# A change to a kernel

A Trainium2 kernel in raw Bass. Each change is traced through the code before it is run; then its result is given, and at the end why.

## The inputs

The reference program's inputs, by name, type and shape:

~~~text
x: float32 [64, 64, 1024]
cond_512: float32 [64, 128]
L0_cond_weights: float32 [4, 64, 64, 3]
L0_cond_biases: float32 [4, 64]
L0_cond_mod_w: float32 [4, 64, 128]
L0_cond_mod_b: float32 [4, 64]
L0_attn_Lambda_ri: float32 [64, 2]
L0_attn_p_ri: float32 [64, 2]
L0_attn_q_ri: float32 [64, 2]
L0_attn_Vc_ri: float32 [64, 64, 2]
L0_attn_Ct_ri: float32 [1, 64, 2]
L0_attn_Bp: float32 [64, 1]
L0_attn_D: float32 [1]
L0_attn_log_step: float32 [1]
L0_cond2_weights: float32 [4, 64, 64, 3]
L0_cond2_biases: float32 [4, 64]
L0_cond2_mod_w: float32 [4, 64, 128]
L0_cond2_mod_b: float32 [4, 64]
L0_ffn_W_base: float32 [1024, 1024]
L0_ffn_b_base: float32 [1024]
L0_ffn_W_router: float32 [8, 1024]
L0_ffn_A: float32 [8, 16, 1024]
L0_ffn_B: float32 [8, 1024, 16]
~~~

## The kernel

This version passes the check below. Parts that the changes do not touch are left out, as marked.

~~~python
from contextlib import ExitStack
import numpy as np
import concourse.bass as bass
from concourse import mybir
F32 = mybir.dt.float32
FR = mybir.dt.float32r
I32 = mybir.dt.int32
U32 = mybir.dt.uint32
ALU = mybir.AluOpType
ACT = mybir.ActivationFunctionType
AX = mybir.AxisListType
B, C, L = 64, 64, 1024
P = 128
SD = 128
NL, KW = 4, 3
TILES = B // 2
LAST = 2 * TILES - 1
NS = 64
E, R = 8, 16
# ... lines 20 to 25 stand in the diff
SCALE = 1.0 / float(np.sqrt(C * KW ** 2))
EPS = 1e-8
LORA = 2.0
# ... lines 29 to 32 left out
BOTH = [sum(UP[i] * DOWN[j - i] for i in range(4) if 0 <= j - i < 4) for j in range(7)]
# ... lines 34 to 40 stand in the diff
HALF = (LOW, HIGH)
ALL = slice(0, P)
# ... lines 43 to 110 left out
def build(nc, d, out):
    with ExitStack() as ctx:
        def sb(name, shape, dt=F32, c=ctx):
            return c.enter_context(nc.sbuf_tensor(name, shape, dt))
        def sem(name):
            return ctx.enter_context(nc.semaphore(name))
        sh = Shared()
        sh.psum = [ctx.enter_context(nc.psum_tensor(f"psum{i}", [P, 2, 512], F32)) for i in range(4)]
        sh.kpad = nc.dram_tensor("kpad", [1, PAD + L], F32, kind="Internal").ap()
        sh.x1d = nc.dram_tensor("x1d", [TILES, P, 2, H], F32, kind="Internal").ap()
        sh.ident = sb("ident", [P, P])
        sh.m0f = sb("m0f", [P, 2, 2, P])
        sh.m0_h = sb("m0_h", [P, 2, 2, P], FR)
        sh.m0_l = sb("m0_l", [P, 2, 2, P], FR)
        sh.cm_h = sb("cm_h", [P, 2, NCM, P], FR)
        sh.cm_l = sb("cm_l", [P, 2, NCM, P], FR)
        sh.em1 = sb("em1", [P, 2, 2, P])
        sh.em2 = sb("em2", [P, 2, 2, C])
        sh.em3 = sb("em3", [P, 2, 3, C])
        sh.w3T = sb("w3T", [P, 2, KW, C])
# ... lines 131 to 143 stand in the diff
        sh.apad_h = sb("apad_h", [P, 2, B, 4], FR)
# ... lines 145 to 157 stand in the diff
        sh.pe_edge = sem("pe_edge")
        sh.edge_a, sh.edge_up, sh.edge_mid = sem("edge_a"), sem("edge_up"), sem("edge_mid")
        sh.edge_step = sem("edge_step")
        sh.edge_steps = 0
        sh.pool_step = sem("pool_step")
        sh.pool_steps = 0
        sh.apad_ready, sh.vfix_ready = sem("apad_ready"), sem("vfix_ready")
# ... lines 165 to 168 left out
def view(t, offset, *dims, rows=ALL):
    whole = t[rows, :]
    return bass.AP(tensor=whole.tensor, offset=whole.offset + offset, ap=[list(whole.ap[0])] + [list(x) for x in dims])
# ... lines 172 to 184 left out
        ins = nc.gpsimd.tensor_copy(sh.xe[to, :, s, k], xg[frm, :, s, i])
# ... lines 186 to 192 left out
        ins = nc.tensor.matmul(bank[:, 0:EB * 10], sh.m0f[:, e // 2, q, :], sh.xe[:, :, :, 2 * q:2 * q + 5],
                               start=q == 0, stop=q == 1)
# ... lines 195 to 198 left out
        ins = nc.tensor.matmul(bank[:, 0:EB * 8], sh.em1[:, e // 2, q, :], sh.ae[:, :, :, q:q + 4], start=q == 0, stop=q == 1)
# ... lines 200 to 203 left out
        ins = nc.tensor.matmul(bank[LOW, 0:EB * 12], sh.em2[:, e // 2, q, :],
                               view(flat4(sh.de), q, (18, EB), (11, 2), (1, 6)), start=q == 0, stop=q == 1)
# ... lines 206 to 209 left out
        ins = nc.tensor.matmul(bank[LOW, 0:EB * 4], sh.em3[:, e // 2, q, :], sh.ee[:, :, :, q:q + 2], start=q == 0, stop=q == 2)
# ... lines 211 to 215 left out
def edge_tab(sh, e, i, n, rows=ALL):
    g = EB * (e % 2)
    return sh.tabs[rows, e // 2, i, g:g + EB].unsqueeze(2).unsqueeze(3).to_broadcast([rows.stop - rows.start, EB, 2, n])
def edge_scale(nc, ve, sh, e, src):
# ... lines 220 to 224 left out
    nc.vector.tensor_scalar(sh.apadf[:, :, :], sh.tabs[:, e // 2, T_B1, g:g + EB].unsqueeze(2).to_broadcast([P, EB, 4]),
                            -1.0, None, ALU.mult)
# ... lines 227 to 232 stand in the diff
    edge_link(ve, sh, V.tensor_copy(sh.apadf[HIGH, :, 2], sh.ae[HIGH, :, 1, 4]))
    V.tensor_copy(sh.apad_h[:, c, g:g + EB, :], sh.apadf[:, :, :])
    edge_link(ve, sh, V.tensor_tensor(sh.ae[:, :, :, :], sh.ae[:, :, :, :], edge_tab(sh, e, T_B1, 5), ALU.add))
    V.memset(sh.ae[HIGH, :, 0, 0:1], 0.0)
    V.memset(sh.ae[LOW, :, 1, 4:5], 0.0).then_inc(sh.edge_a, 1)
    V.tensor_tensor(sh.apad_l[:, c, g:g + EB, :], sh.apadf[:, :, :], sh.apad_h[:, c, g:g + EB, :].bitcast(F32),
                    ALU.subtract).then_inc(sh.apad_ready, 1)
def edge_ve1(nc, ve, sh, e, bank):
    V = nc.vector
    ve.wait_ge(sh.pe_edge, 4 * e + 2)
    et = sh.et[:, :, :, 0:4]
# ... lines 244 to 250 left out
    for half, shift in ((LOW, 0), (HIGH, 1)):
        for src, odd in ((LOW, 0), (HIGH, 1)):
# ... lines 253 to 256 left out
    V = nc.vector
# ... lines 258 to 260 left out
    for half, odd in ((LOW, 0), (HIGH, 1)):
        ins = V.tensor_tensor(view(flat4(sh.ee), 1, (8, EB), (3, 2), (1, 3), rows=half), sh.et[LOW, :, :, odd:6:2],
                              edge_tab(sh, e, T_B3, 3, LOW), ALU.add)
    ins.then_inc(sh.edge_mid, 1)
def edge_ve3(nc, ve, sh, e, bank):
    V, c, g = nc.vector, e // 2, EB * (e % 2)
# ... lines 267 to 269 left out
    for half, odd in ((LOW, 1), (HIGH, 0)):
        ins = V.tensor_scalar(sh.vfix[half, c, g:g + EB, :], sh.et[LOW, :, :, odd], sh.vec[LOW, 1, c, 3:4], None, ALU.add)
    ins.then_inc(sh.vfix_ready, 1)
# ... lines 273 to 279 stand in the diff
        styT = sb("styT", [SD, B])
# ... lines 281 to 290 left out
        demt = sb("demt", [P, 2 * NL, B])
# ... lines 292 to 298 stand in the diff
        opp = roles[:, 0:16].rearrange("p (a b) -> p a b", a=2)
# ... lines 300 to 330 left out
        conv_in = sem("conv_in")
# ... lines 332 to 338 stand in the diff
# ... lines 339 to 363 left out
# ... lines 364 to 370 stand in the diff
        def tail(r):
            return view(kcol, 1 - r, (1, 2), (2, P))
        with nc.Block() as block:
            @block.sync
            def _(sp):
# ... lines 376 to 383 left out
# ... lines 384 to 391 stand in the diff
                sp.dma_start(sh.kpad[0:1, PAD:].rearrange("a (n m) -> (a n) m", n=8), kout[:, :]).then_inc(k_out, 16)
                sp.wait_ge(k_out, 32)
# ... lines 394 to 400 stand in the diff
                G.memset(zero[:, :], 0.0).then_inc(zero_set, 1)
                pool.wait_ge(zero_set, 1)
                G.memset(kcol[:, 0:1], 0.0).then_inc(kcol_pad, 1)
# ... lines 404 to 440 left out
# ... lines 441 to 448 stand in the diff
# ... lines 449 to 454 left out
                act.dma_start(sh.iota8[:, :], d["c_iota"]).then_inc(late_in, 16)
                act.wait_ge(conv_in, 32)
                A(m0_h[:, :, :, :], m0f[:, :, :, :], ACT.Copy).then_inc(mats_hi, 1)
# ... lines 458 to 466 stand in the diff
                act.wait_ge(kcol_ready, 1)
                A(toep_h[:, 0, :], kcol[:, 1:L + 1:2], ACT.Copy).then_inc(toep_hi, 1)
# ... lines 469 to 474 left out
            def _(pe):
# ... lines 476 to 530 left out
            def _(ve):
                V = nc.vector
                steps = [0]
                def link(ins):
                    steps[0] += 1
                    ins.then_inc(chain, 1)
                    ve.wait_ge(chain, steps[0])
# ... lines 538 to 548 left out
                for xr, xim, re, im, nim in XS:
                    V.scalar_tensor_tensor(out=re, in0=yv[:, :, 1], scalar=xim, in1=re, op0=ALU.mult, op1=ALU.add)
                    last = V.scalar_tensor_tensor(out=nim, in0=yv[:, :, 0], scalar=xim, in1=im, op0=ALU.mult,
# ... lines 552 to 592 left out
                for c in range(2):
                    last = V.scalar_tensor_tensor(out=den[:, c, :], in0=roots[:, c, :], scalar=rate, in1=tmp[:, c, :],
# ... lines 595 to 632 left out
                for c in range(2):
                    last = V.tensor_tensor(Y[10 + c], F[0][c], Y[8 + c], ALU.subtract)
# ... lines 635 to 653 left out
                bb = [vec[:, 1, :, l:l + 1].to_broadcast([P, 2, B]) for l in range(NL)]
                T = [tabs[:, :, i, :] for i in range(NTAB)]
# ... lines 656 to 678 left out
                def sum_up(tasks):
                    for r in range(KW):
                        for to, terms in tasks:
                            if r < len(terms):
# ... lines 683 to 685 left out
                                else:
                                    last = V.scalar_tensor_tensor(out=to, in0=w, scalar=f, in1=to, op0=ALU.mult,
# ... lines 688 to 703 left out
                V.tensor_tensor(xmid[:, :, :], xmid[:, :, :], T[T_B3], ALU.add).then_inc(beta_ready, 1)
                sum_up([(sh.em3[HALF[i % 2], :, i // 2, :],
                         [(w3T[HALF[i % 2], :, k, :], DOWN[i - k]) for k in range(KW) if 0 <= i - k < 4]) for i in range(6)])
                edge_scale(nc, ve, sh, 1, xgA[:, EB:B, :])
# ... lines 708 to 714 stand in the diff
# ... lines 715 to 719 left out
                V.tensor_tensor(tdif[:, 1, :], kcol[:, 2:L + 2:2], kcol[:, 1:L + 1:2], ALU.subtract).then_inc(tdif_ready, 1)
# ... lines 721 to 728 left out
# ... lines 729 to 735 stand in the diff
# ... lines 736 to 739 left out
    xs_h = sb("xs_h", [P, 2, H + 2], FR)
# ... lines 741 to 758 stand in the diff
    xo = sb("xo", [P, L])
    s_odd = xo[:, 0:3 * P].rearrange("p (j b c) -> p j b c", j=3, b=2)
    s_sum = xo[:, H:H + 3 * P].rearrange("p (j b c) -> p j b c", j=3, b=2)
# ... lines 762 to 768 left out
    hwT_h, hwT_l = s_h[:, 0, :], s_h[:, 1, :]
# ... lines 770 to 782 stand in the diff
    s4_tail, x1_tail = sem("s4_tail"), sem("x1_tail")
# ... lines 784 to 792 stand in the diff
# ... lines 793 to 795 left out
    def at(g, n=1, i=0):
        return n * g + i + 1
    def here(*tiles_):
        return all(not isinstance(g, int) or 0 <= g <= LAST for g in tiles_)
    def place(g, c):
        return (g // TILES, g % TILES) if isinstance(g, int) else (c, g - TILES * c)
    def one(t):
        return slice(t, t + 1) if isinstance(t, int) else bass.ds(t, 1)
    def batch(t, b):
        return slice(2 * t + b, 2 * t + b + 1) if isinstance(t, int) else bass.ds(t * 2 + b, 1)
    def batches(t):
        return slice(2 * t, 2 * t + 2) if isinstance(t, int) else bass.ds(t * 2, 2)
# ... lines 808 to 818 left out
    def turn_is(i, *which):
        return isinstance(i, int) and i in which
    def first(g, c):
        return here(g) and place(g, c)[0] == 0
    def second(g, c):
        return here(g) and place(g, c)[0] == 1
    def chunk(i, c):
        return 0 <= i < CHUNKS if isinstance(i, int) else c == 0
    with nc.Block() as block:
        @block.sync
        def _(sp):
            def body(i, c=None):
                if chunk(i, c):
                    if not isinstance(i, int) or i:
# ... lines 833 to 838 stand in the diff
# ... lines 839 to 841 left out
                if first(i - 1, c):
                    _, t = place(i - 1, c)
# ... lines 844 to 846 left out
                if second(i - 1, c):
                    _, t = place(i - 1, c)
# ... lines 849 to 855 left out
                if second(i - 2, c):
                    _, t = place(i - 2, c)
# ... lines 858 to 884 stand in the diff
                sp.wait_ge(x1_out, 32 * (TILES // 2 if g == 0 else TILES))
                sp.wait_ge(sh.edge_laid, 2 + g)
                for s in range(2):
                    for b in range(2):
                        src = x1d[16 * g:16 * g + 16, :, b, (H - 4) * s:(H - 4) * s + 4].rearrange("t p n -> p t n")
                        sp.dma_start(sh.xg[:, b:EB:2, 4 * s:4 * s + 4], src).then_inc(sh.edge_in, 16)
            iterations(sp, body)
            sp.wait_ge(out_done, 16 * TILES)
        @block.gpsimd
        def _(pool):
            G = nc.gpsimd
# ... lines 896 to 915 stand in the diff
        @block.scalar
        def _(act):
            A = nc.scalar.activation
            def tab(c, t, b, i):
                return tabs[:, c, i, batch(t, b)]
# ... lines 921 to 924 left out
            def composed1(g, c):
                c, t = place(g, c)
# ... lines 927 to 950 stand in the diff
                    .then_inc(u_hi, 1)
            def odd_times(g):
                A(s_odd.rearrange("m j b c -> m b j c"),
                  ps_x[:, :, :].rearrange("m b (j q c) -> m b j q c", q=2, c=C)[:, :, 0:3, 0, :], ACT.Copy).then_inc(odd_out, 1)
            def body(i, c=None):
                if here(i - 1):
# ... lines 957 to 972 stand in the diff
                    o = slice(i * CHUNK, (i + 1) * CHUNK) if isinstance(i, int) else bass.ds(i * CHUNK, CHUNK)
                    act.wait_ge(wst_in, 16 * (i + 1))
                    A(wt_h[:, o], wst[:, :], ACT.Copy).then_inc(w_hi, 1)
                if second(i - 1, c):
                    _, t = place(i - 1, c)
                    act.wait_ge(gate_step, GATE * t + 4)
                    A(gate[:, 1:2], gate[:, 0:1], ACT.Exp).then_inc(act_exp, 1)
                if here(i + 2):
                    composed1(i + 2, c)
            iterations(act, body)
        @block.vector
        def _(ve):
# ... lines 985 to 991 left out
            def composed1(g, c):
                c, t = place(g, c)
                ve.wait_ge(c1_hi, at(g))
                V.scalar_tensor_tensor(out=c1_l[:, :], in0=ps_step[:, 0:5 * C], scalar=tabp[:, c, 1, one(t)],
                                       in1=c1_h[:, :].bitcast(F32), op0=ALU.mult, op1=ALU.subtract).then_inc(c1_lo, 1)
# ... lines 997 to 1002 stand in the diff
                    if n < 2:
                        V.tensor_scalar(to, src[:, k0:k1 + 1:2, :], BOTH[j], None, ALU.mult).then_inc(blur, 1)
                    else:
                        ve.wait_ge(blur, at(g, NBLUR, n - 1))
# ... lines 1007 to 1029 stand in the diff
                    ins = V.tensor_scalar(view(whole, 0, (APW, 2), (H + 1, 2), (1, 2)),
                                          pad[:, c, batches(t), :].rearrange("p b (s n) -> p b s n", s=2).bitcast(F32),
                                          0.0, None, ALU.add)
# ... lines 1033 to 1039 stand in the diff
                if first(g, c):
                    ve.wait_ge(odd_out, at(g))
                V.tensor_tensor(u_l[:, :, :, :].rearrange("m k b c -> m b k c"),
                                ps_x[:, :, :].rearrange("m b (k c) -> m b k c", c=C),
                                u_h[:, :, :, :].rearrange("m k b c -> m b k c").bitcast(F32), ALU.subtract).then_inc(u_lo, 1)
            def even_and_odd(g):
# ... lines 1046 to 1055 stand in the diff
                V.tensor_tensor(xr[:, :, 3 * P:H], ps_tail.rearrange("p (q n) -> p q n", q=2), xr[:, :, 3 * P:H], ALU.add)\
# ... lines 1057 to 1105 left out
            def body(i, c=None):
                if here(i - 1):
                    turned(i - 1, c)
                if first(i - 1, c):
# ... lines 1110 to 1138 stand in the diff
                    edge_scale(nc, ve, sh, e, sh.xg[:, :, :])
# ... lines 1140 to 1150 left out
        def _(pe):
            def product(to, parts, first_, last):
                ins = None
                for n, (stat_h, stat_l, mov_h, mov_l) in enumerate(parts):
                    end = last and n == len(parts) - 1
                    nc.tensor.matmul(to, stat_h, mov_h, start=first_ and n == 0, stop=False, skip_group_check=True)
                    nc.tensor.matmul(to, stat_h, mov_l, start=False, stop=False, skip_group_check=True)
                    ins = nc.tensor.matmul(to, stat_l, mov_h, start=False, stop=end, skip_group_check=True)
# ... lines 1159 to 1166 stand in the diff
                c, _ = place(g, c)
# ... lines 1168 to 1172 left out
            def step2(g, c):
                c, _ = place(g, c)
                pe.wait_ge(c1_lo, at(g))
                for k in (2, 1, 0):
# ... lines 1177 to 1190 stand in the diff
                    for j in range(4):
                        ins = nc.tensor.transpose(ps_x[:, b, P * j:P * j + P], v3[:, b, P * j:P * j + P], ident[:, :])
                ins.then_inc(tr_done, 1)
# ... lines 1194 to 1200 stand in the diff
                pe.wait_ge(s_lo, at(g))
# ... lines 1202 to 1213 left out
            def body(i, c=None):
# ... lines 1215 to 1221 stand in the diff
                        pe.wait_ge(out_ready, 1)
                    else:
                        pe.wait_ge(x1_ready, i - 1)
                    edge_pe0(nc, pe, sh, e, ps_p)
                if turn_is(i, 31, 35):
# ... lines 1227 to 1229 left out
                    else:
                        pe.wait_ge(x1_ready, i - 1)
                    edge_pe2(nc, pe, sh, e, ps_p)
# ... lines 1233 to 1239 stand in the diff
                    edge_pe3(nc, pe, sh, 2 if turn_is(i, 31) else 3, ps_p)
# ... lines 1241 to 1254 left out
                if second(i - 1, c):
                    _, t = place(i - 1, c)
# ... lines 1257 to 1268 left out
                if here(i + 2):
                    if here(i + 1):
                        pe.wait_ge(blur, at(i + 1, NBLUR, NBLUR - 1))
                    step1(i + 2, c)
                if second(i - 1, c):
# ... lines 1274 to 1289 stand in the diff
        "L0_attn_p_ri", "L0_attn_q_ri", "L0_attn_Vc_ri", "L0_attn_Ct_ri", "L0_attn_Bp", "L0_attn_D",
# ... lines 1291 to 1309 left out
~~~

## The check

Each version is built for the chip and then run in the instruction-level simulator with its race detector on. The run must end, and the outputs must be finite and agree with the reference within bounds. A version can fail by a data race, a semaphore race, a deadlock, NaN or inf, wrong values, a read of memory that it has not written, or a refusal by the build. The simulator fills memory that was never written with NaN and refuses most reads of bytes that still belong to an earlier tile.

## Change 1, to the kernel above

~~~diff
--- before.py
+++ after.py
@@ -20,6 +20,7 @@
 ER = E * R
 KT = L // P
 H = L // 2
+Q = L // 4
 WCOLS = L + ER + E
 CHUNKS = 29
 CHUNK = KT * WCOLS // CHUNKS
@@ -34,7 +35,7 @@
 NCM = 2 * KW
 EB = 32
 APW = 516
-T_IN, T_S1, T_B1, T_S2, T_B2, T_S3, T_B3, T_S4, T_BETA, T_C0, T_C1, NTAB = range(12)
+T_IN, T_S1, T_B1, T_S2, T_B2, T_S3, T_B3, T_S4, T_BETA, T_BETA4, T_C0, T_C1, NTAB = range(13)
 GATE = 10
 NBLUR = 8
 LOW, HIGH = slice(0, C), slice(C, P)
@@ -131,13 +132,12 @@
         sh.tabs = sb("tabs", [P, 2, NTAB, B])
         sh.tabp = sb("tabp", [P, 2, 2, TILES])
         sh.vec = sb("vec", [P, 2, 2, NL])
-        sh.bt_h = sb("bt_h", [ER, L], FR)
-        sh.bt_l = sb("bt_l", [ER, L], FR)
-        sh.toep_h = sb("toep_h", [P, 3, H], FR)
-        sh.toep_l = sb("toep_l", [P, 3, H], FR)
+        lag = sb("lag", [P, 2, 3, H], FR)
+        sh.toep_h, sh.toep_l = lag[:, 0, :, :], lag[:, 1, :, :]
+        flat = lag[:, :, :, :].rearrange("p a b n -> p (a b n)")
+        sh.bt_h, sh.bt_l = flat[:, 0:L], flat[:, L:2 * L]
         sh.tail_h = sb("tail_h", [P, 2, 2, P], FR)
         sh.tail_l = sb("tail_l", [P, 2, 2, P], FR)
-        sh.bbase = sb("bbase", [P, L])
         sh.iota8 = sb("iota8", [P, E])
         sh.xin = sb("xin", [P, 2, H])
         sh.vfix = sb("vfix", [P, 2, B, 2])
@@ -145,13 +145,12 @@
         sh.apad_l = sb("apad_l", [P, 2, B, 4], FR)
         sh.xg = sb("xg", [P, EB, 8])
         sh.xe = sb("xe", [P, EB, 2, 7])
-        sh.ae = sb("ae", [P, EB, 2, 5])
         sh.apadf = sb("apadf", [P, EB, 4])
         sh.et = sb("et", [P, EB, 2, 6])
+        sh.ae = sh.et[:, :, :, 0:5]
         sh.de = sb("de", [P, EB, 2, 9])
         sh.ee = sb("ee", [P, EB, 2, 4])
         sh.xin_in = sem("xin_in")
-        sh.bbase_in = sem("bbase_in")
         sh.edge_pads = sem("edge_pads")
         sh.edge_in = sem("edge_in")
         sh.edge_scaled, sh.edge_laid = sem("edge_scaled"), sem("edge_laid")
@@ -227,6 +226,8 @@
 def edge_ve0(nc, ve, sh, e, bank):
     V, c, g = nc.vector, e // 2, EB * (e % 2)
     ve.wait_ge(sh.pe_edge, 4 * e + 1)
+    if e:
+        ve.wait_ge(sh.vfix_ready, e)
     edge_link(ve, sh, V.tensor_tensor(sh.ae[:, :, :, :], bank[:, 0:EB * 10].rearrange("p (b s n) -> p b s n", s=2, n=5),
                                       edge_tab(sh, e, T_S1, 5), ALU.mult))
     V.tensor_copy(sh.apadf[LOW, :, 1], sh.ae[LOW, :, 0, 0])
@@ -273,7 +274,7 @@
 def setup(nc, d, sb_, sem, sh):
     psum, ident, m0f, m0_h, m0_l, cm_h, cm_l = sh.psum, sh.ident, sh.m0f, sh.m0_h, sh.m0_l, sh.cm_h, sh.cm_l
     tabs, tabp, vec, w3T = sh.tabs, sh.tabp, sh.vec, sh.w3T
-    bt_h, bt_l, toep_h, toep_l = sh.bt_h, sh.bt_l, sh.toep_h, sh.toep_l
+    toep_h, toep_l = sh.toep_h, sh.toep_l
     with ExitStack() as ctx:
         def sb(name, shape, dt=F32):
             return sb_(name, shape, dt, ctx)
@@ -292,7 +293,6 @@
         dema = sb("dema", [P, 2 * NL, B])
         xmid = sb("xmid", [P, 2, B])
         xgA = sb("xgA", [P, B, 8])
-        bt = sb("bt", [ER, L])
         ssm = sb("ssm", [P, 3 * NS + 10])
         roots = sb("roots", [P, 4, 512])
         roles = sb("roles", [P, 16 + 2 * P + 16])
@@ -332,7 +332,6 @@
         roles_in = sem("roles_in")
         fold_in = sem("fold_in")
         ends_in = sem("ends_in")
-        bt_in = sem("bt_in")
         late_in = sem("late_in")
         pe_style = sem("pe_style")
         ssq_ready = sem("ssq_ready")
@@ -364,7 +363,6 @@
         tdif_ready = sem("tdif_ready")
         toep_hi, tail_hi = sem("toep_hi"), sem("tail_hi")
         mats_hi, mats_lo = sem("mats_hi"), sem("mats_lo")
-        bt_hi = sem("bt_hi")
         chain = sem("chain")
         def bank(i):
             return psum[i // 2][:, i % 2, :]
@@ -384,8 +382,6 @@
                 sp.dma_start(sh.em2[:, :, :, :].rearrange("p a b c -> p (a b c)"), d["em2"]).then_inc(fold_in, 16)
                 sp.dma_start(xgA[:, :, :].rearrange("p a b -> p (a b)"), d["x_ends"]).then_inc(ends_in, 16)
                 sp.dma_start(sh.xin[:, :, :], d["x_ph"][0]).then_inc(sh.xin_in, 16)
-                sp.dma_start(bt[:, :], d["ffn_B"]).then_inc(bt_in, 16)
-                sp.dma_start(sh.bbase[:, :], d["b_base"].broadcast_to([P, L])).then_inc(sh.bbase_in, 16)
                 sp.wait_ge(zero_set, 1)
                 sp.dma_start(sh.kpad[0:1, 0:PAD], zero[:, :]).then_inc(k_out, 16)
                 sp.wait_ge(k_ready, 2)
@@ -394,7 +390,6 @@
                 sp.dma_start(toep[:, :], bass.AP(tensor=sh.kpad.tensor, offset=PAD - 2 * (P - 1), ap=[[2, P], [1, L]]))\
                     .then_inc(toep_in, 16)
                 sp.wait_ge(toep_in, 16)
-                sp.wait_ge(sh.bbase_in, 16)
             @block.gpsimd
             def _(pool):
                 G = nc.gpsimd
@@ -441,8 +436,6 @@
                 edge_lay(nc, pool, sh, 1)
                 pool.wait_ge(sh.edge_laid, 2)
                 G.tensor_tensor(cm_l[:, 1, :, :], cmf[:, 1, :, :], cm_h[:, 1, :, :].bitcast(F32), ALU.subtract)
-                pool.wait_ge(bt_hi, 1)
-                G.tensor_tensor(bt_l[:, :], bt[:, :], bt_h[:, :].bitcast(F32), ALU.subtract)
             @block.scalar
             def _(act):
                 A = nc.scalar.activation
@@ -458,9 +451,6 @@
                 act.wait_ge(var_ready, 1)
                 A(dema[:, :, :], demt[:, :, :], ACT.Sqrt).then_inc(root_ready, 1)
                 A(cm_h[:, :, :, :], cmf[:, :, :, :], ACT.Copy).then_inc(mats_hi, 1)
-                act.wait_ge(bt_in, 16)
-                A(bt_h[:, :], bt[:, :], ACT.Copy, scale=LORA)
-                A(bt[:, :], bt[:, :], ACT.Copy, scale=LORA).then_inc(bt_hi, 1)
                 act.wait_ge(late_in, 48)
                 act.wait_ge(pe_toep, 1)
                 A(kcol[:, 1:L + 1].rearrange("p (a b) -> p a b", a=2), psum[0][:, :, :], ACT.Copy).then_inc(kcol_ready, 1)
@@ -708,7 +698,9 @@
                 edge_ve1(nc, ve, sh, 0, bank(6))
                 ve.wait_ge(pe_beta, 3)
                 link(V.tensor_tensor(xmid[:, :, :], bank(5)[:, 2 * P:3 * P].rearrange("p (c b) -> p c b", c=2), T[T_S4], ALU.mult))
-                link(V.tensor_tensor(T[T_BETA], xmid[:, :, :], bb[3], ALU.add))
+                link(V.tensor_tensor(xmid[:, :, :], xmid[:, :, :], bb[3], ALU.add))
+                V.tensor_scalar(T[T_BETA], xmid[:, :, :], 0.5, None, ALU.mult)
+                V.tensor_scalar(T[T_BETA4], xmid[:, :, :], 2.0, None, ALU.mult)
                 edge_ve2(nc, ve, sh, 0, bank(6))
                 edge_ve3(nc, ve, sh, 0, bank(6))
                 edge_ve0(nc, ve, sh, 1, bank(7))
@@ -729,7 +721,7 @@
                 V.tensor_tensor(toep_l[:, 1:3, :], tdif[:, :, :], toep_h[:, 1:3, :].bitcast(F32), ALU.subtract)
 def tiles(nc, d, out, sb, sem, sh):
     psum, ident, m0_h, m0_l, cm_h, cm_l, w3T = sh.psum, sh.ident, sh.m0_h, sh.m0_l, sh.cm_h, sh.cm_l, sh.w3T
-    tabs, tabp, bbase, iota8 = sh.tabs, sh.tabp, sh.bbase, sh.iota8
+    tabs, tabp, iota8 = sh.tabs, sh.tabp, sh.iota8
     bt_h, bt_l, toep_h, toep_l = sh.bt_h, sh.bt_l, sh.toep_h, sh.toep_l
     xin, x1d = sh.xin, sh.x1d
     x1_flat = x1d.rearrange("t p b n -> (t p) b n")
@@ -741,18 +733,25 @@
     xs_l = sb("xs_l", [P, 2, H + 2], FR)
     a_h = sb("a_h", [P, 2, APW], FR)
     a_l = sb("a_l", [P, 2, APW], FR)
-    v3 = sb("v3", [P, 2, H])
+    vbuf = sb("vbuf", [P, 2 * H + 2 * Q])
+    v3 = vbuf[:, 0:2 * H].rearrange("p (b n) -> p b n", b=2)
+    by_odd = vbuf[:, 2 * H:].rearrange("p (m b) -> p b m", b=2)
     u_h = sb("u_h", [P, KT, 2, C], FR)
     u_l = sb("u_l", [P, KT, 2, C], FR)
-    vm_h = sb("vm_h", [P, 2, 512], FR)
-    vm_l = sb("vm_l", [P, 2, 512], FR)
+    vm_f = sb("vm_f", [P, 2, 2, 2, P])
+    vm_ff = vm_f[:, :, :, :, :].rearrange("p b k q n -> p b (k q n)")
+    vm_h = sb("vm_h", [P, 2, 4 * P], FR)
+    vm_l = sb("vm_l", [P, 2, 4 * P], FR)
+    vs_h = sb("vs_h", [P, 2, 2, P], FR)
+    vs_l = sb("vs_l", [P, 2, 2, P], FR)
+    as_h = sb("as_h", [P, 2, Q + 1], FR)
+    as_l = sb("as_l", [P, 2, Q + 1], FR)
+    a_f = sb("a_f", [P, 2, Q])
     x3_h = sb("x3_h", [P, KW * C], FR)
     x3_l = sb("x3_l", [P, KW * C], FR)
     c1_h = sb("c1_h", [P, 5 * C], FR)
     c1_l = sb("c1_l", [P, 5 * C], FR)
     vv = sb("vv", [P, 7, C])
-    vv_h = sb("vv_h", [P, 7 * C], FR)
-    vv_l = sb("vv_l", [P, 7 * C], FR)
     xr = sb("xr", [P, 2, H])
     s_h = sb("s_h", [P, 3, P], FR)
     s_l = sb("s_l", [P, 3, P], FR)
@@ -770,13 +769,17 @@
     pads_ready = sem("pads_ready")
     xin_in = sh.xin_in
     xr_in, x1r_in, x1_out, out_done = sem("xr_in"), sem("x1r_in"), sem("x1_out"), sem("out_done")
-    vmh_in, vml_in = sem("vmh_in"), sem("vml_in")
+    vm_in, vm_hi, vm_lo = sem("vm_in"), sem("vm_hi"), sem("vm_lo")
+    vs_sum, vs_hi, vs_lo = sem("vs_sum"), sem("vs_hi"), sem("vs_lo")
     wst_in, w_hi, w_lo = sem("wst_in"), sem("w_hi"), sem("w_lo")
     in_hi, in_lo = sem("in_hi"), sem("in_lo")
     l0_done, a_hi, a_lo, a_pad = sem("l0_done"), sem("a_hi"), sem("a_lo"), sem("a_pad")
+    a_odd, odd_fix, as_sum, as_hi, as_lo = sem("a_odd"), sem("odd_fix"), sem("as_sum"), sem("as_hi"), sem("as_lo")
     x3_hi, x3_lo, step1_done, c1_hi, c1_lo = sem("x3_hi"), sem("x3_lo"), sem("step1_done"), sem("c1_hi"), sem("c1_lo")
-    step2_done, blur, vv_hi, vv_lo = sem("step2_done"), sem("blur"), sem("vv_hi"), sem("vv_lo")
-    v_done, v3_val, v3_fix, tr_done = sem("v_done"), sem("v3_val"), sem("v3_fix"), sem("tr_done")
+    step2_done, blur = sem("step2_done"), sem("blur")
+    pair_done, pair_out, third_done, third_out = sem("pair_done"), sem("pair_out"), sem("third_done"), sem("third_out")
+    v3_odd, v3_val, v3_fix, tr_done = sem("v3_odd"), sem("v3_val"), sem("v3_fix"), sem("tr_done")
+    in_scaled = sem("in_scaled")
     u_hi, u_lo = sem("u_hi"), sem("u_lo")
     odd_out, sum_ready, s_hi, s_lo = sem("odd_out"), sem("sum_ready"), sem("s_hi"), sem("s_lo")
     s4_both, s4_done, x1_both, x1_ready = sem("s4_both"), sem("s4_done"), sem("x1_both"), sem("x1_ready")
@@ -784,9 +787,11 @@
     xo_ready, pe_gate, gate_step, act_exp = sem("xo_ready"), sem("pe_gate"), sem("gate_step"), sem("act_exp")
     hw_ready, pe_hwT, hwT_hi, hwT_lo = sem("hw_ready"), sem("pe_hwT"), sem("hwT_hi"), sem("hwT_lo")
     pe_out, out_ready = sem("pe_out"), sem("out_ready")
+    bt_in, bt_hi, bt_lo, bbase_in = sem("bt_in"), sem("bt_hi"), sem("bt_lo"), sem("bbase_in")
     ps_step, ps_p = psum[0][:, 0, :], psum[0][:, 1, :]
     ps_q = psum[1]
     ps_x, ps_y = psum[2], psum[3]
+    ps_pair, ps_third = ps_y[:, 0, :], ps_y[:, 1, :]
     ps_hwT = ps_y[:, 0, 0:P]
     ps_tail = ps_y[:, 0, 0:2 * P]
     W3RD = 386
@@ -833,6 +838,9 @@
                         sp.wait_ge(w_lo, i)
                     o = sp.snap(i * CHUNK) if not isinstance(i, int) else i * CHUNK
                     sp.dma_start(wst[:, :], d["ffn"][:, bass.ds(o, CHUNK)]).then_inc(wst_in, 16)
+                if turn_is(i, TILES + 1):
+                    sp.wait_ge(s_lo, TILES)
+                    sp.dma_start(xo[:, :], d["ffn_B"]).then_inc(bt_in, 16)
                 if first(i - 2, c):
                     _, t = place(i - 2, c)
                     sp.wait_ge(x1_ready, t + 1)
@@ -858,27 +866,31 @@
                     sp.wait_ge(out_ready, t + 1)
                     row = P * t if isinstance(t, int) else sp.snap(t * P)
                     sp.dma_start(out_rows[bass.ds(row, P), :], xo[:, :]).then_inc(out_done, 16)
+                if second(i - 1, c):
+                    _, t = place(i - 1, c)
+                    if isinstance(t, int) and t == 0:
+                        sp.wait_ge(bt_lo, 1)
+                    else:
+                        sp.wait_ge(out_done, 16 * t)
+                    sp.dma_start(xo[:, :], d["b_base"].broadcast_to([P, L])).then_inc(bbase_in, 16)
                 if turn_is(i, 29):
                     ends(0)
                 if turn_is(i, 33):
                     ends(1)
                 if here(i + 1):
-                    sp.wait_ge(vv_hi, at(i + 1))
+                    sp.wait_ge(blur, at(i + 1, NBLUR, NBLUR - 1))
                     if not here(i):
                         sp.wait_ge(pads_ready, 1)
                     if here(i):
-                        sp.wait_ge(v_done, at(i, 2, 1))
-                    for src, dst, val, done in ((vv_h, vm_h, None, vmh_in), (vv_l, vm_l, vv_lo, vml_in)):
-                        if val is not None:
-                            sp.wait_ge(val, at(i + 1))
-                        for b in range(2):
-                            for half, o in ((LOW, 0), (HIGH, C)):
-                                sp.dma_start(dst[half, b, o:o + 7 * C].bitcast(F32), src[HALF[b], :].bitcast(F32))\
-                                    .then_inc(done, 16)
+                        sp.wait_ge(vs_lo, at(i))
+                    for b in range(2):
+                        for half_, o in ((LOW, 0), (HIGH, C)):
+                            sp.dma_start(vm_ff[half_, b, o:o + 7 * C],
+                                         vv[HALF[b], :, :].rearrange("p k c -> p (k c)")).then_inc(vm_in, 16)
                 if here(i + 3):
                     s, t = place(i + 3, c)
                     if here(i + 2):
-                        sp.wait_ge(in_lo, at(i + 2, 2, 1))
+                        sp.wait_ge(in_lo, at(i + 2))
                     src = d["x_ph"] if s == 0 else x1d
                     sp.dma_start(xin[:, :, :], src[one(t), :, :, :].rearrange("t p b n -> (t p) b n")).then_inc(xin_in, 16)
             def ends(g):
@@ -896,20 +908,55 @@
             for t in (xs_h, xs_l):
                 G.memset(t[:, :, 0:1].bitcast(F32), 0.0)
             for o in (0, 7 * C):
-                for t in (vm_h, vm_l):
-                    ins = G.memset(t[:, :, o:o + C].bitcast(F32), 0.0)
+                G.memset(vm_ff[:, :, o:o + C], 0.0)
+            for t in (as_h, as_l):
+                ins = G.memset(t[:, :, Q:Q + 1].bitcast(F32), 0.0)
             ins.then_inc(pads_ready, 1)
+            def combined(g):
+                pool.wait_ge(pair_out, at(g, 2, 1))
+                pool.wait_ge(third_out, at(g, 2, 1))
+                G.tensor_tensor(v3[:, :, 1:H:2], v3[:, :, 1:H:2], by_odd, ALU.subtract).then_inc(v3_odd, 1)
+                pool.wait_ge(v3_odd, at(g, 2, 0))
+                G.tensor_tensor(v3[:, :, 1:H - 1:2], v3[:, :, 1:H - 1:2], v3[:, :, 2:H:2], ALU.subtract).then_inc(v3_odd, 1)
+                pool.wait_ge(v3_odd, at(g, 2, 1))
+                G.tensor_tensor(v3[:, :, 0:H:2], v3[:, :, 0:H:2], by_odd, ALU.add).then_inc(v3_val, 1)
+            def sum_low(g):
+                pool.wait_ge(s_hi, at(g))
+                G.tensor_tensor(s_l[:, :, :].rearrange("m j (b c) -> m j b c", b=2), s_sum,
+                                s_h[:, :, :].rearrange("m j (b c) -> m j b c", b=2).bitcast(F32), ALU.subtract).then_inc(s_lo, 1)
+            def pair_sums(g):
+                pool.wait_ge(vm_lo, at(g))
+                G.tensor_tensor(vm_f[:, :, :, 0, :], vm_f[:, :, :, 0, :], vm_f[:, :, :, 1, :], ALU.add).then_inc(vs_sum, 1)
+            def pair_sums_low(g):
+                pool.wait_ge(vs_hi, at(g))
+                if not isinstance(g, int) or g:
+                    pool.wait_ge(third_done, at(g - 1, 2, 1))
+                G.tensor_tensor(vs_l[:, :, :, :], vm_f[:, :, :, 0, :], vs_h[:, :, :, :].bitcast(F32), ALU.subtract)\
+                    .then_inc(vs_lo, 1)
+            def inputs(g):
+                pool.wait_ge(in_hi, at(g))
+                G.tensor_tensor(xs_l[:, :, 1:H + 1], xin[:, :, :], xs_h[:, :, 1:H + 1].bitcast(F32), ALU.subtract).then_inc(in_lo, 1)
+            def column_sums_low(g):
+                pool.wait_ge(as_hi, at(g))
+                G.tensor_tensor(as_l[:, :, 0:Q], a_f[:, :, :], as_h[:, :, 0:Q].bitcast(F32), ALU.subtract)\
+                    .then_inc(as_lo, 1)
             def body(i, c=None):
+                if first(i - 1, c):
+                    sum_low(i - 1)
+                if here(i):
+                    combined(i)
                 if second(i - 1, c):
                     _, t = place(i - 1, c)
-                    if isinstance(t, int) and t == 0:
-                        pool.wait_ge(x1_ready, TILES)
-                        pool.wait_ge(s_lo, TILES)
-                    else:
-                        pool.wait_ge(out_done, 16 * t)
+                    pool.wait_ge(bbase_in, 16 * (t + 1))
                     pool.wait_ge(x1r_in, 32 * (t + 1))
                     G.tensor_tensor(xo[:, :].rearrange("p (n q) -> p n q", q=2), xr[:, :, :].rearrange("p q n -> p n q"),
-                                    bbase[:, :].rearrange("p (n q) -> p n q", q=2), ALU.add).then_inc(xo_ready, 1)
+                                    xo[:, :].rearrange("p (n q) -> p n q", q=2), ALU.add).then_inc(xo_ready, 1)
+                if here(i + 1):
+                    column_sums_low(i + 1)
+                    pair_sums(i + 1)
+                    pair_sums_low(i + 1)
+                if here(i + 2):
+                    inputs(i + 2)
                 if turn_is(i, 29, 33):
                     edge_lay(nc, pool, sh, 2 if turn_is(i, 29) else 3)
             iterations(pool, body)
@@ -927,24 +974,42 @@
                 act.wait_ge(step1_done, at(g))
                 A(c1_h[:, :], ps_step[:, 0:5 * C], ACT.Copy, scale=tabp[:, c, 1, one(t)]).then_inc(c1_hi, 1)
             def composed2(g):
-                act.wait_ge(blur, at(g, NBLUR, NBLUR - 1))
-                A(vv_h[:, :], vv[:, :, :].rearrange("p k c -> p (k c)"), ACT.Copy).then_inc(vv_hi, 1)
+                act.wait_ge(vm_in, 64 * (g + 1))
+                if not isinstance(g, int) or g:
+                    act.wait_ge(pair_done, at(g - 1, 2, 1))
+                A(vm_h[:, :, :], vm_ff, ACT.Copy).then_inc(vm_hi, 1)
+            def sums_high(g):
+                act.wait_ge(as_sum, at(g))
+                A(as_h[:, :, 0:Q], a_f[:, :, :], ACT.Copy).then_inc(as_hi, 1)
+                act.wait_ge(vs_sum, at(g))
+                A(vs_h[:, :, :, :], vm_f[:, :, :, 0, :], ACT.Copy).then_inc(vs_hi, 1)
             def inputs(g, c):
                 c, t = place(g, c)
                 act.wait_ge(xin_in, 16 * (g + 1))
                 for b in range(2):
-                    A(xs_h[:, b, 1:H + 1], xin[:, b, :], ACT.Copy, scale=tab(c, t, b, T_IN)).then_inc(in_hi, 1)
+                    ins = A(xin[:, b, :], xin[:, b, :], ACT.Copy, scale=tab(c, t, b, T_IN))
+                ins.then_inc(in_scaled, 1)
+                act.wait_ge(in_scaled, at(g))
+                A(xs_h[:, :, 1:H + 1], xin[:, :, :], ACT.Copy).then_inc(in_hi, 1)
             def layer0(g, c):
                 c, t = place(g, c)
                 for b in range(2):
                     act.wait_ge(l0_done, at(g, 2, b))
+                    if b == 0 and (not isinstance(g, int) or g):
+                        act.wait_ge(as_lo, at(g - 1))
+                    A(a_f[:, b, :], ps_x[:, b, 0:H:2], ACT.Copy, scale=tab(c, t, b, T_S1)).then_inc(a_odd, 1)
                     A(a_h[:, b, 1:H + 1], ps_x[:, b, :], ACT.Copy, scale=tab(c, t, b, T_S1)).then_inc(a_hi, 1)
-            def cond_out(g, c):
+            def pair_evacuated(g, b, c):
                 c, t = place(g, c)
+                act.wait_ge(pair_done, at(g, 2, b))
+                A(view(vbuf, H * b, (2 * H + b - H * b, 2), (2, Q)), ps_pair.rearrange("p (r m) -> p r m", r=2), ACT.Identity,
+                  scale=tab(c, t, b, T_S4), bias=tab(c, t, b, T_BETA)).then_inc(pair_out, 1)
+            def third_evacuated(g, c):
+                c, t = place(g, c)
+                act.wait_ge(third_done, at(g, 2, 1))
                 for b in range(2):
-                    act.wait_ge(v_done, at(g, 2, b))
-                    A(v3[:, b, :], ps_y[:, b, :], ACT.Identity, scale=tab(c, t, b, T_S4), bias=tab(c, t, b, T_BETA))\
-                        .then_inc(v3_val, 1)
+                    A(v3[:, b, 1:H:2], ps_third[:, Q * b:Q * b + Q], ACT.Identity, scale=tab(c, t, b, T_S4),
+                      bias=tab(c, t, b, T_BETA4)).then_inc(third_out, 1)
             def turned(g):
                 act.wait_ge(tr_done, at(g))
                 A(u_h[:, :, :, :].rearrange("m k b c -> m b k c"), ps_x[:, :, :].rearrange("m b (k c) -> m b k c", c=C), ACT.Copy)\
@@ -957,16 +1022,24 @@
                     turned(i - 1)
                 if first(i - 1, c):
                     odd_times(i - 1)
+                if here(i):
+                    pair_evacuated(i, 0, c)
                 if here(i + 2):
                     scaled3(i + 2, c)
                 if first(i - 1, c):
                     act.wait_ge(sum_ready, at(i - 1))
                     A(s_h[:, :, :].rearrange("m j (b c) -> m j b c", b=2), s_sum, ACT.Copy).then_inc(s_hi, 1)
                 if here(i):
-                    cond_out(i, c)
+                    pair_evacuated(i, 1, c)
+                    third_evacuated(i, c)
+                if turn_is(i, TILES + 1):
+                    act.wait_ge(s4_done, TILES)
+                    act.wait_ge(bt_in, 16)
+                    A(bt_h, xo[:, :], ACT.Copy, scale=LORA).then_inc(bt_hi, 1)
                 if here(i + 1):
+                    layer0(i + 1, c)
                     composed2(i + 1)
-                    layer0(i + 1, c)
+                    sums_high(i + 1)
                 if here(i + 2):
                     inputs(i + 2, c)
                 if chunk(i, c):
@@ -997,6 +1070,8 @@
             def blurs(g):
                 src = ps_step[:, 0:7 * C].rearrange("p (k c) -> p k c", c=C)
                 ve.wait_ge(step2_done, at(g))
+                if not isinstance(g, int) or g:
+                    ve.wait_ge(vm_in, 64 * g)
                 todo = ((0, 0, 6), (6, 2, 6), (2, 0, 6), (1, 1, 5), (4, 0, 6), (3, 1, 5), (6, 0, 0), (5, 1, 5))
                 for n, (j, k0, k1) in enumerate(todo):
                     to = vv[:, (k0 + j) // 2:(k1 + j) // 2 + 1, :]
@@ -1007,23 +1082,26 @@
                         V.scalar_tensor_tensor(out=to, in0=src[:, k0:k1 + 1:2, :], scalar=BOTH[j], in1=to,
                                                op0=ALU.mult, op1=ALU.add).then_inc(blur, 1)
             def composed2(g):
-                ve.wait_ge(vv_hi, at(g))
-                V.tensor_tensor(vv_l[:, :], vv[:, :, :].rearrange("p k c -> p (k c)"), vv_h[:, :].bitcast(F32), ALU.subtract)\
-                    .then_inc(vv_lo, 1)
-            def inputs(g, c):
-                c, t = place(g, c)
-                for b in range(2):
-                    ve.wait_ge(in_hi, at(g, 2, b))
-                    V.scalar_tensor_tensor(out=xs_l[:, b, 1:H + 1], in0=xin[:, b, :], scalar=tabs[:, c, T_IN, batch(t, b)],
-                                           in1=xs_h[:, b, 1:H + 1].bitcast(F32), op0=ALU.mult, op1=ALU.subtract)\
-                        .then_inc(in_lo, 1)
+                ve.wait_ge(vm_hi, at(g))
+                V.tensor_tensor(vm_l[:, :, :], vm_ff, vm_h[:, :, :].bitcast(F32), ALU.subtract)\
+                    .then_inc(vm_lo, 1)
             def layer0(g, c):
                 c, t = place(g, c)
                 for b in range(2):
                     ve.wait_ge(a_hi, at(g, 2, b))
+                    if b:
+                        ve.wait_ge(a_odd, at(g, 2, 1))
+                        V.tensor_tensor(a_f[:, :, 0], sh.apad_h[:, c, batches(t), 1].bitcast(F32), sh.apad_l[:, c, batches(t), 1].bitcast(F32),
+                                        ALU.add).then_inc(odd_fix, 1)
                     V.scalar_tensor_tensor(out=a_l[:, b, 1:H + 1], in0=ps_x[:, b, :], scalar=tabs[:, c, T_S1, batch(t, b)],
                                            in1=a_h[:, b, 1:H + 1].bitcast(F32), op0=ALU.mult, op1=ALU.subtract)\
                         .then_inc(a_lo, 1)
+                ve.wait_ge(odd_fix, at(g))
+                for b in range(2):
+                    ins = V.scalar_tensor_tensor(out=a_f[:, b, :], in0=ps_x[:, b, 1:H:2],
+                                                 scalar=tabs[:, c, T_S1, batch(t, b)], in1=a_f[:, b, :],
+                                                 op0=ALU.mult, op1=ALU.add)
+                ins.then_inc(as_sum, 1)
                 ve.wait_ge(a_lo, at(g, 2, 1))
                 for to, pad in ((a_h, sh.apad_h), (a_l, sh.apad_l)):
                     whole = to[:, :, :].rearrange("p b n -> p (b n)")
@@ -1033,7 +1111,7 @@
                 ins.then_inc(a_pad, 1)
             def row_ends(g, c):
                 c, t = place(g, c)
-                ve.wait_ge(v3_val, at(g, 2, 1))
+                ve.wait_ge(v3_val, at(g))
                 V.tensor_scalar(v3[:, :, 0:H:H - 1], sh.vfix[:, c, batches(t), :], 0.0, None, ALU.add).then_inc(v3_fix, 1)
             def turned(g, c):
                 ve.wait_ge(u_hi, at(g))
@@ -1046,10 +1124,6 @@
                 V.tensor_tensor(s_sum.rearrange("m j b c -> m b j c"),
                                 ps_x[:, :, :].rearrange("m b (j q c) -> m b j q c", q=2, c=C)[:, :, 0:3, 1, :],
                                 s_odd.rearrange("m j b c -> m b j c"), ALU.add).then_inc(sum_ready, 1)
-            def sum_low(g):
-                ve.wait_ge(s_hi, at(g))
-                V.tensor_tensor(s_l[:, :, :].rearrange("m j (b c) -> m j b c", b=2), s_sum,
-                                s_h[:, :, :].rearrange("m j (b c) -> m j b c", b=2).bitcast(F32), ALU.subtract).then_inc(s_lo, 1)
             def residual(g):
                 ve.wait_ge(xr_in, 16 * (g + 1))
                 ve.wait_ge(s4_tail, at(g))
@@ -1110,29 +1184,30 @@
                     even_and_odd(i - 1)
                 if here(i + 2):
                     scaled3(i + 2, c)
-                if first(i - 1, c):
-                    sum_low(i - 1)
                 if turn_is(i, 30, 34):
                     edge_ve0(nc, ve, sh, 2 if turn_is(i, 30) else 3, ps_p)
                 if turn_is(i, 31, 35):
                     edge_ve2(nc, ve, sh, 2 if turn_is(i, 31) else 3, ps_p)
                 if here(i + 1):
                     blurs(i + 1)
-                    composed2(i + 1)
-                if here(i):
-                    row_ends(i, c)
+                if turn_is(i, TILES + 1):
+                    ve.wait_ge(bt_hi, 1)
+                    V.scalar_tensor_tensor(out=bt_l, in0=xo[:, :], scalar=LORA, in1=bt_h.bitcast(F32),
+                                           op0=ALU.mult, op1=ALU.subtract).then_inc(bt_lo, 1)
                 if turn_is(i, 30, 34):
                     edge_ve1(nc, ve, sh, 2 if turn_is(i, 30) else 3, ps_p)
                 if turn_is(i, 31, 35):
                     edge_ve3(nc, ve, sh, 2 if turn_is(i, 31) else 3, ps_p)
                 if here(i + 1):
                     layer0(i + 1, c)
-                if here(i + 2):
-                    inputs(i + 2, c)
+                if here(i):
+                    row_ends(i, c)
                 if chunk(i, c):
                     o = slice(i * CHUNK, (i + 1) * CHUNK) if isinstance(i, int) else bass.ds(i * CHUNK, CHUNK)
                     ve.wait_ge(w_hi, i + 1)
                     V.tensor_tensor(wt_l[:, o], wst[:, :], wt_h[:, o].bitcast(F32), ALU.subtract).then_inc(w_lo, 1)
+                if here(i + 1):
+                    composed2(i + 1)
                 if turn_is(i, 29, 33):
                     e = 2 if turn_is(i, 29) else 3
                     ve.wait_ge(sh.edge_in, 64 * (e - 1))
@@ -1159,8 +1234,8 @@
                 return ins
             def layer0(g, c):
                 c, _ = place(g, c)
+                pe.wait_ge(in_lo, at(g))
                 for b in range(2):
-                    pe.wait_ge(in_lo, at(g, 2, b))
                     product(ps_x[:, b, :], [(m0_h[:, c, q, :], m0_l[:, c, q, :], xs_h[:, b, q:q + H], xs_l[:, b, q:q + H])
                                             for q in range(2)], True, True).then_inc(l0_done, 1)
             def step1(g, c):
@@ -1177,14 +1252,24 @@
                     ins = product(ps_step[:, C * (2 - k):C * (7 - k)],
                                   [(cm_h[:, c, KW + k, :], cm_l[:, c, KW + k, :], c1_h[:, :], c1_l[:, :])], k == 2, k == 0)
                 ins.then_inc(step2_done, 1)
-            def composite(g, b):
+            def pair(g, b):
                 if b == 0:
                     pe.wait_ge(a_pad, at(g))
-                    pe.wait_ge(vmh_in, 64 * (g + 1))
-                    pe.wait_ge(vml_in, 64 * (g + 1))
-                product(ps_y[:, b, :], [(vm_h[:, b, P * q:P * q + P], vm_l[:, b, P * q:P * q + P],
-                                         a_h[:, b, q:q + H], a_l[:, b, q:q + H]) for q in range(4)], True, True)\
-                    .then_inc(v_done, 1)
+                    pe.wait_ge(vm_hi, at(g))
+                    pe.wait_ge(vm_lo, at(g))
+                else:
+                    pe.wait_ge(pair_out, at(g, 2, 0))
+                for r in range(2):
+                    ins = product(ps_pair[:, Q * r:Q * r + Q],
+                                  [(vm_h[:, b, P * q:P * q + P], vm_l[:, b, P * q:P * q + P],
+                                    a_h[:, b, q:q + H:2], a_l[:, b, q:q + H:2]) for q in (r, r + 2)], True, True)
+                ins.then_inc(pair_done, 1)
+            def third(g, b):
+                if b == 0:
+                    pe.wait_ge(as_lo, at(g))
+                    pe.wait_ge(vs_lo, at(g))
+                product(ps_third[:, Q * b:Q * b + Q], [(vs_h[:, b, k, :], vs_l[:, b, k, :], as_h[:, b, k:k + Q], as_l[:, b, k:k + Q])
+                                                       for k in range(2)], True, True).then_inc(third_done, 1)
             def turn(g):
                 pe.wait_ge(v3_fix, at(g))
                 for b in range(2):
@@ -1194,7 +1279,7 @@
             def rows(k):
                 return (u_h[:, k, :, :].rearrange("p b c -> p (b c)"), u_l[:, k, :, :].rearrange("p b c -> p (b c)"))
             def s4(g):
-                pe.wait_ge(v3_val, at(g + 1, 2, 0))
+                pe.wait_ge(pair_out, at(g + 1, 2, 1))
                 product(ps_tail, [(*rows(7 - r), sh.tail_h[:, r, :, :].rearrange("p q n -> p (q n)"),
                                    sh.tail_l[:, r, :, :].rearrange("p q n -> p (q n)")) for r in range(2)], True, True)\
                     .then_inc(s4_tail, 1)
@@ -1215,7 +1300,7 @@
                 if here(i):
                     if first(i - 2, c):
                         pe.wait_ge(x1_tail, i - 1)
-                    composite(i, 0)
+                    pair(i, 0)
                 if turn_is(i, 30, 34):
                     e = 2 if turn_is(i, 30) else 3
                     if turn_is(i, 34):
@@ -1233,7 +1318,9 @@
                 if here(i + 1):
                     step2(i + 1, c)
                 if here(i):
-                    composite(i, 1)
+                    pair(i, 1)
+                    third(i, 0)
+                    third(i, 1)
                 if turn_is(i, 30, 34):
                     edge_pe1(nc, pe, sh, 2 if turn_is(i, 30) else 3, ps_p)
                 if turn_is(i, 31, 35):
@@ -1274,16 +1361,19 @@
                     _, t = place(i - 1, c)
                     pe.wait_ge(hw_ready, t + 1)
                     if here(i):
-                        pe.wait_ge(v3_val, at(i, 2, 0))
+                        pe.wait_ge(pair_out, at(i, 2, 1))
                     nc.tensor.transpose(ps_hwT, hw[:, :], ident[:, :]).then_inc(pe_hwT, 1)
                     ffn(2)
                     pe.wait_ge(hwT_lo, t + 1)
+                    if turn_is(i, TILES + 1):
+                        pe.wait_ge(bt_lo, 1)
                     for n, (ps, o, w) in enumerate(sums):
                         ins = product(ps, [(hwT_h, hwT_l, bt_h[:, o:o + w], bt_l[:, o:o + w])], False, True)
                     ins.then_inc(pe_out, 1)
                 if here(i):
                     if here(i + 1):
                         pe.wait_ge(a_lo, at(i + 1, 2, 1))
+                        pe.wait_ge(as_sum, at(i + 1))
                     turn(i)
             iterations(pe, body)
 _INS = ["x", "cond_512", "L0_cond_weights", "L0_cond_biases", "L0_cond_mod_w", "L0_cond_mod_b", "L0_attn_Lambda_ri",
~~~

### Trace

1. The diff, in order.
- Constants: Q = 256; NTAB becomes 13 with T_BETA4.
- Shared buffers: `lag` [P,2,3,512] holds toep_h/toep_l, and bt_h/bt_l alias its first 2048 floats; bbase and its semaphore go; `ae` becomes a view of `et`.
- edge_ve0: a wait on vfix_ready for e > 0.
- setup: bt load, scale and split removed; T_BETA is halved and T_BETA4 doubled.
- tiles, buffers: vbuf (v3 plus by_odd), vm_f, vs_h/l, as_h/l, a_f; vv_h/vv_l removed; new semaphores; ps_pair and ps_third are the two banks of ps_y.
- sync: ffn_B and later b_base go into xo; vv goes to vm_f by four DMAs per tile.
- gpsimd: new memsets, combined, sum_low, pair_sums, pair_sums_low, inputs, column_sums_low.
- scalar: composed2 splits vm_ff; sums_high; in-place scaling of xin; pair and third evacuations; bt_h; new body order.
- vector: blurs waits vm_in; composed2 gives vm_l; layer0 builds a_f; row_ends moves; composed2 moves below the weight chunk.
- tensor: pair/third replace composite; waits on v3_val become pair_out; bt_lo wait at turn 33.

2. Space. Per partition, removed: bt_h/bt_l 8 KiB, bbase 4, vv_h/vv_l 3.5, ae 1.25. Added: tabs 0.5, vbuf 2, vm_f 4, vs 4, as about 4, a_f 2. Net growth is about zero, and setup's own `bt` also goes. Space raises nothing.

3. Does `ae` over `et` collide? edge_ve1 writes `et[...,0:4]` only after `ve.wait_ge(sh.pe_edge, 4 * e + 2)`, that is, after the matmul that reads ae. The next edge's ae write comes after `ve.wait_ge(sh.vfix_ready, e)`, incremented by the last reader of et in edge e-1. Vector reaches e = 1 with vfix_ready already due from edge_ve3 of edge 0. This closes on that wait.

4. bt over toep. bt_h takes floats 0..1023 and bt_l 1024..2047 of `lag`; toep_h is 0..1535. At turn 33 scalar does `act.wait_ge(s4_done, TILES)` before writing bt_h, and vector waits bt_hi before bt_l. The source xo gets ffn_B after `sp.wait_ge(s_lo, TILES)`; s_lo = 32 is reached by sum_low(31) at i = 32. b_base overwrites xo after `bt_lo`. These orders hold as far as printed; the inside of s4 is partly left out.

5. First trip of the i+1 stage, i = -1 (g = 0 in that stage).
 - Sync: `sp.wait_ge(blur, 8)`, pads_ready, four DMAs; vm_in = 64.
 - Scalar: layer0(0); composed2(0) waits vm_in 64 and gives vm_hi = 1; sums_high(0) waits as_sum 1, then vs_sum 1.
 - Vector: blurs(0), layer0(0); chunk(-1) is false, so composed2(0) follows directly; vm_lo = 1.
 - Gpsimd: column_sums_low(0), pair_sums(0) waits vm_lo 1, vs_sum = 1, and pair_sums_low(0) gives vs_lo = 1.
 No cycle on this trip: a_f's element 0 is rewritten after `a_odd`, and the as_sum ops follow odd_fix.

6. Second trip of that stage, i = 0 (g = 1 in the i+1 stage). Here chunk(0) is true. Early parts first: pair(0,0), pair_evacuated, pair(0,1) after pair_out 1, third(0,0..1) after as_lo 1 and vs_lo 1; third_evacuated; combined(0) waits pair_out 2 and third_out 2 and gives v3_val 1. Vector's layer0(1) needs a_hi from scalar's layer0(1), which stands before composed2. row_ends(0) needs v3_val 1. All of these can proceed, where the left-out layer0 placement on the tensor queue allows.

7. Scalar at i = 0, after layer0(1). composed2(1) waits vm_in 128; sync sends those after blur for tile 1 and `vs_lo` 1, so vm_hi = 2. Then sums_high(1): as_sum 2 arrives from vector's layer0(1); next is `act.wait_ge(vs_sum, at(g))`, at(1) = 2. Only after that do inputs(2) and the chunk follow: `act.wait_ge(wst_in, 16 * (i + 1))` and `A(wt_h[:, o], wst[:, :], ACT.Copy).then_inc(w_hi, 1)`. So w_hi is still 0 while scalar waits for vs_sum = 2.

8. Who raises vs_sum to 2? Only pair_sums(1) on gpsimd, after `pool.wait_ge(vm_lo, at(g))`, vm_lo ≥ 2. Who raises vm_lo to 2? Only vector's composed2(1). In vector's new body order it stands after
 `ve.wait_ge(w_hi, i + 1)` and the wt_l subtraction. At i = 0 that wait is w_hi ≥ 1. Can another instruction raise w_hi? The only printed increment is scalar's wt_h copy, one per chunk, and the i = 0 copy is the first.

9. The ring: scalar waits vs_sum 2, held by gpsimd; gpsimd waits vm_lo 2, held by vector; vector waits w_hi 1, held by scalar's later instruction. Each engine runs its own instruction stream and these waits block that stream; the Trainium skill's architecture page describes engines meeting only through semaphores, so nothing pulls the later wt_h copy ahead of the wait. The old order had vector's composed2 above the chunk, so no such ring arose there. The same ring would recur on every i from 0 to 28, and timing does not alter it.

10. Another place: the zero pads of vm_f. Gpsimd memsets columns 0:64 and 448:512 once. The DMA fills LOW rows at 0:448 and HIGH rows at 64:512, so HIGH 0:64 must stay zero. But pair_sums writes `vm_f[:, :, :, 0, :]`, columns 0:128 and 256:384, adding 128:256 and 384:512. HIGH 0:64 then becomes HIGH 128:192, nonzero, and no printed line clears it. For tile 1, composed2 would split that stale block into vm_h as a false tap. That would give wrong values, but the affected product pair(1, ...) comes at i = 1, past the ring of step 9.

11. Buffers touched before the ring. xin scaled in place is reloaded only after in_lo. as_h for tile 1 is overwritten after third_evacuated(0). vm_h for tile 1 follows `pair_done` for tile 0, and vm_l follows vm_hi. vbuf: b = 0 writes by_odd at 1024 + 2m and b = 1 at 1025 + 2m, disjoint. a_f for tile 1 waits as_lo 1. No unordered pair shows in the printed lines.

12. Weighing: the three-engine ring at i = 0 is certain on every schedule and is met before the stale pads of vm_f can reach an output. The forecast is a deadlock among scalar (vs_sum), gpsimd (vm_lo) and vector (w_hi); the wrong taps from tile 1 rank second.

Verdict before the run: it deadlocks (chance of passing: 2 in 100).

### Result

The version deadlocked.

~~~text
DeadlockException: Deadlock detected!
simulate(): machine quiescent with 56 timeline(s) still parked — deadlock:
  core 0 I-1287: parked on SemWait { wait: SyncWait { sync_type: semaphore, id: 163, ant_name: Some("vs_sum"), wait_mode: sem_ge_imm, wait_value: Some(2), wait_reg: None }, receive_overhead_ns: 8 }
  core 0 I-2011: parked on SemWait { wait: SyncWait { sync_type: semaphore, id: 167, ant_name: Some("w_hi"), wait_mode: sem_ge_imm, wait_value: Some(1), wait_reg: None }, receive_overhead_ns: 7 }
[cut]
~~~

## Trying a fix

Step 9 found it: `I-1287` is scalar parked on `vs_sum` at 2, `I-2011` vector parked on `w_hi` at 1; the cut message does not print gpsimd's `vm_lo` wait. Vector's `composed2` must precede the chunk. Step 10's stale pads need clearing after their last readers too.

~~~diff
--- before.py
+++ after.py
@@ -883,5 +883,5 @@
                         sp.wait_ge(pads_ready, 1)
                     if here(i):
-                        sp.wait_ge(vs_lo, at(i))
+                        sp.wait_ge(vs_lo, at(i, 2, 1))
                     for b in range(2):
                         for half_, o in ((LOW, 0), (HIGH, C)):
@@ -934,4 +934,6 @@
                 G.tensor_tensor(vs_l[:, :, :, :], vm_f[:, :, :, 0, :], vs_h[:, :, :, :].bitcast(F32), ALU.subtract)\
                     .then_inc(vs_lo, 1)
+                pool.wait_ge(vs_lo, at(g, 2, 0))
+                G.memset(vm_ff[:, :, 0:C], 0.0).then_inc(vs_lo, 1)
             def inputs(g):
                 pool.wait_ge(in_hi, at(g))
@@ -1203,10 +1205,10 @@
                 if here(i):
                     row_ends(i, c)
+                if here(i + 1):
+                    composed2(i + 1)
                 if chunk(i, c):
                     o = slice(i * CHUNK, (i + 1) * CHUNK) if isinstance(i, int) else bass.ds(i * CHUNK, CHUNK)
                     ve.wait_ge(w_hi, i + 1)
                     V.tensor_tensor(wt_l[:, o], wst[:, :], wt_h[:, o].bitcast(F32), ALU.subtract).then_inc(w_lo, 1)
-                if here(i + 1):
-                    composed2(i + 1)
                 if turn_is(i, 29, 33):
                     e = 2 if turn_is(i, 29) else 3
@@ -1268,5 +1270,5 @@
                 if b == 0:
                     pe.wait_ge(as_lo, at(g))
-                    pe.wait_ge(vs_lo, at(g))
+                    pe.wait_ge(vs_lo, at(g, 2, 0))
                 product(ps_third[:, Q * b:Q * b + Q], [(vs_h[:, b, k, :], vs_l[:, b, k, :], as_h[:, b, k:k + Q], as_l[:, b, k:k + Q])
                                                        for k in range(2)], True, True).then_inc(third_done, 1)
~~~

Scalar raises `vm_hi` before it waits for `vs_sum`, so vector can now give `vm_lo` and the ring opens. The memset restores HIGH 0:64 before the next DMAs; LOW 0:64 is reloaded by them. `vs_lo` now counts two per tile, ending at 128, and its three waits match. No tile or semaphore is added. Left-out gate and PSUM code, never reached so far, may still hide a race or a second ring. Chance of passing: 77 in 100.

The patched version passed the check.

The pass confirms that the three waits can be met and that the values stay within bounds; the patched version was not run on a chip. It cures the fault. The next tile's DMAs now wait for the pad memset, as the reuse of those bytes requires. Neither the move nor the memset was tested alone. The forecast's "never reached so far" fits only versions with this change: the kernel before it passed with its own left-out code.

## Why change 1 failed

The deciding rule comes from the code: a wait blocks its engine's stream, so an increment placed behind it cannot meet it. Before the change, vector's `composed2` stood above the chunk, and in the printed lines scalar did not wait, before its own chunk, for anything that this call gives for the same tile. A chip would hang too (not run): the Trainium skill's page on debugging hangs names an unsatisfiable set of semaphore waits as a cause.

The pads have a rule of their own: a zero written once lasts only while nothing else writes those bytes. Before the change, the DMAs into `vm_h` and `vm_l` left out the zero columns and no printed line added into them; gpsimd's new `pair_sums` adds into the zero columns of `vm_f`.

The trace in hindsight. The forecast was right, and steps 7 to 9 decided it. One detail of step 1 is false: `range(13)` is unpacked into thirteen names, the last of them `NTAB`, so `NTAB` becomes 12 and not 13. The ring does not rest on it, and step 2's 0.5 KiB for tabs (one more row) is right.

Step 10's second fault is real in the code, but no run showed it alone. The patched version removes it by a memset of columns 0:64 after the last readers of each tile.

Step 4 (the inside of s4) and step 6 (layer0's place on the tensor queue) rested on left-out lines. The first run settled that the waits for tile 1 were reached. The patched version ran to the end and passed, turn 33 included, so neither doubt turned into a failure.

To carry over. When a change adds a wait to one engine's loop body and moves a call on another engine, list what each blocked engine still has to increment below its wait, and follow the chain on each trip where a further conditional part becomes active (here i = 0, the first trip with both the chunk and `composed2`).
